# A change to a kernel

A Trainium2 kernel in raw Bass. Each change is traced through the code before it is run; then its result is given, and at the end why.

## The inputs

The reference program's inputs, by name, type and shape:

~~~text
x: float32 [32, 256, 256]
ctx_1024: float32 [32, 120, 256]
mask_S2_ik0: int32 [120]
L0_attn_Wq: float32 [256, 256]
L0_attn_bq: float32 [256]
L0_attn_Wk: float32 [256, 256]
L0_attn_bk: float32 [256]
L0_attn_Wv: float32 [256, 256]
L0_attn_bv: float32 [256]
L0_attn_Wo: float32 [256, 256]
L0_attn_bo: float32 [256]
L0_attn_Wq_lsr: float32 [16, 16, 32]
L0_attn_Wk_lsr: float32 [16, 16, 32]
L0_xattn_qkv_w: float32 [768, 256]
L0_xattn_proj_w: float32 [256, 256]
L0_xattn_proj_b: float32 [256]
L0_ffn_W_r: float32 [256, 256]
L0_ffn_W_k: float32 [256, 256]
L0_ffn_W_v: float32 [256, 256]
L0_ffn_mu_r: float32 [256]
L0_ffn_mu_k: float32 [256]
~~~

## The kernel

This version passes the check below. Parts that the changes do not touch are left out, as marked.

~~~python
from contextlib import ExitStack
import concourse.bass as bass
from concourse import mybir
F32 = mybir.dt.float32
F32R = mybir.dt.float32r
BF16 = mybir.dt.bfloat16
I32 = mybir.dt.int32
ALU = mybir.AluOpType
ACT = mybir.ActivationFunctionType
AX_X = mybir.AxisListType.X
P = 128
RING = 3
HEADS, DH, RANK = 16, 16, 32
# ... lines 14 to 16 left out
IN, SCORES, PROBS, CROSS, FFN = range(5)
LAST_SKEW = FFN
# ... lines 19 to 21 left out
class Batch:
    def __init__(self, at, skew):
        self.n = at - skew
        self.slot = self.n % RING
        self.turn = self.n // RING
    def chunks_done(self, order, c):
# ... lines 28 to 37 stand in the diff
    es = ExitStack()
    with es:
        def sb(name, shape, dt=F32):
            return es.enter_context(nc.sbuf_tensor(name, shape, dt))
        def ps(name, shape, dt=F32):
            return es.enter_context(nc.psum_tensor(name, shape, dt))
        def sem(name):
            return es.enter_context(nc.semaphore(name))
        ident = sb("ident", [P, P])
        identb = sb("identb", [P, P], BF16)
        mask_s = sb("mask_s", [P, 4, P], BF16)
        mask_t = sb("mask_t", [P, 4, P], BF16)
        ones_row = sb("ones_row", [1, P])
        neg_half = sb("neg_half", [P, NT])
# ... lines 52 to 65 stand in the diff
        bq_fold = sb("bq_fold", [P, KC])
        c1 = sb("c1", [P, C])
# ... lines 68 to 74 stand in the diff
        row_max = sb("row_max", [P, NT, 2, HEADS // 2])
        shift_parts = sb("shift_parts", [HEADS, 2, T], F32R)
        shift = shift_parts[:, 1, :].bitcast(F32)
        v_pad = [sb(f"v_pad{r}", [P, NT, HEADS, VW]) for r in range(RING)]
        p = [sb(f"p{c}", [P, 1024]) for c in range(6)]
        yu = sb("yu", [P, HEADS // 4, T])
        yu_flat = yu[:].rearrange("p a b -> p (a b)")
# ... lines 82 to 96 stand in the diff
        sum1 = sb("sum1", [P, NT, C])
        sum2 = sb("sum2", [P, NT, C])
        rows = sum2[0:1, :, :]
        sum3 = sb("sum3", [P, NT, C])
        bn = [sb(f"bn{i}", [P, NT, 6]) for i in range(3)]
# ... lines 102 to 108 left out
        x1T = sb("x1T", [P, KC, T])
# ... lines 110 to 117 left out
        x2T = sb("x2T", [P, KC, 1 + T])
# ... lines 119 to 121 left out
        k_act = [sb("k_act_" + part, [P, KC, T], F32R) for part in ("hi", "lo")]
        r_tanh = sb("r_tanh", [P, NT, C])
# ... lines 124 to 126 left out
        k_act_f32 = x1T
        x3 = sum3
        parts_dram = [[nc.dram_tensor(f"parts_dram{s}_{r}", [KC * P, 2, T], F32, kind="Internal").ap()
                       for r in range(RING)] for s in range(2)]
        ps_s = ps("ps_s", [P, 1024])
        ps_t = ps("ps_t", [P, 1024])
        ps_o = ps("ps_o", [P, NT, 512])
        ps_m = [ps(f"ps_m{i}", [P, 512]) for i in range(2)]
# ... lines 135 to 148 stand in the diff
        yu_ready = [sem(f"yu_ready{c}") for c in range(2)]
        v_ = sems("xT_lo", "yT_lo", "q_lo", "k_lo", "o_inverse", "y_ready", "shift_done", "shift_hi", "shift_lo",
                  "s2_max_done", "s2_neg_done", "s2_rec_done", "a_ready", "sum1_done", "sum2_done", "sum3_done",
                  "gated_done", "xr_ready", "xk_ready", "xk_lo", "k_act_lo")
        bn_done = [sem(f"bn_done{i}") for i in range(3)]
        mv_done = [sem(f"mv_done{i}") for i in range(3)]
        g_ = sems("x_c_ready", "x1p_ready", "dx_done", "xr_lo")
        var_done = [sem(f"var_done{i}") for i in range(3)]
        rstd_done = [sem(f"rstd_done{i}") for i in range(3)]
        neg_mean_done = [sem(f"neg_mean_done{i}") for i in range(3)]
        offset_done = [sem(f"offset_done{i}") for i in range(3)]
        x_loaded = sem("x_loaded")
# ... lines 161 to 172 stand in the diff
        consts_ready = sem("consts_ready")
        consts_step = sem("consts_step")
        dve_consts = sem("dve_consts")
        ident_ready = sem("ident_ready")
# ... lines 177 to 194 stand in the diff
            return ps_m[WHERE[what][0]]
        def bank_free(pe, what, at):
            bank, i = WHERE[what]
            users = BANK_USERS[bank]
            for back in range(1, 3 * len(users)):
                j = (i - back) % len(users)
                _, skew, read = users[j]
                at_j = at + (i - back - j) // len(users)
                if live(at_j, skew):
                    pe.wait_ge(read, Batch(at_j, skew).n + 1)
                    break
            return ps_m[bank]
# ... lines 207 to 218 left out
        def flat(t):
            return t[:].rearrange("p a b -> p (a b)")
        def live(at, skew):
            return 0 <= Batch(at, skew).n < B
        def run_steps(step, ahead=0, between=None):
            for t in range(B + LAST_SKEW + ahead):
                step(t)
                if t == 0 and between:
# ... lines 227 to 245 stand in the diff
            for i, v in enumerate((bo, proj_b)):
                sp.dma_start(rows[:, i, :], v.rearrange("(o c) -> o c", o=1)).then_inc(small_loaded, 16)
            sp.dma_start(mask_i[:], mask_in.rearrange("(m o) -> m o", o=1)).then_inc(small_loaded, 16)
# ... lines 249 to 256 stand in the diff
                at = at - 1
                b = Batch(at, IN)
                if live(at, PROBS):
                    c = Batch(at, PROBS)
                    wait(sp, v_["sum1_done"], c.n)
                    sp.dma_start(x_res[:], tokens(x, c.n).rearrange("(j p) c -> p j c", p=P)).then_inc(x_res_loaded, 16)
                if live(at, IN):
                    if b.n == 0:
                        sp.wait_ge(consts_ready, 1)
                    if b.n >= RING:
                        before_it = Batch(at - 3, IN)
                        sp.wait_ge(t_filled, before_it.chunks_done(T_ORDER, T_ORDER[-1]))
                    for s, ready, which in ((0, "q_lo", (0, 0, 1)), (1, "k_lo", (0, 1, 0))):
                        sp.wait_ge(v_[ready], b.n + 1)
                        sp.dma_start(parts_dram[s][b.slot].rearrange("(a p) w t -> p a w t", p=P), parts[s][:].bitcast(F32)) \
                            .then_inc(parts_saved[s][b.slot], 16)
                        sp.wait_ge(parts_saved[s][b.slot], b.dma_count(1))
                        for g in range(2):
                            for row, part in enumerate(which):
                                src = parts_dram[s][b.slot].rearrange("(j g d) w t -> g w d j t", g=2, d=DH)[g, part]
                                r0 = 64 * g + DH * row
                                sp.dma_start(stack[s][b.slot][r0:r0 + DH].bitcast(F32), src) \
# ... lines 279 to 286 stand in the diff
                    for g in range(2):
                        for part in range(2):
                            r0 = 64 * g + ONES_ROW + part
                            sp.dma_start(stack[0][c.slot][r0:r0 + 1].bitcast(F32),
                                         shift_parts[8 * g:8 * g + 8, part, :].bitcast(F32)).then_inc(shift_loaded[c.slot], 16)
                if live(at, FFN):
                    c = Batch(at, FFN)
                    for j in range(NT):
                        sp.wait_ge(x3_ready[j], c.n + 1)
                        sp.dma_start(tokens(out, c.n)[j * P:(j + 1) * P, :], x3[:, j, :]).then_inc(out_saved, 16)
            run_steps(step, ahead=1)
            sp.wait_ge(out_saved, 16 * NT * B)
        @block.tensor
        def _(pe):
            bank_no = [0]
# ... lines 302 to 337 stand in the diff
                                            raw["Wq"][:, a, k * P:(k + 1) * P], lsr_prod[:, a, :], start=True, stop=True)
            last.then_inc(setup_filled, 1)
            bank = setup_bank()
            for a in range(KC):
# ... lines 342 to 352 stand in the diff
                        last = nc.tensor.matmul(bank[:, k * C:(k + 1) * C], raw["Wxk"][:, a, k * P:(k + 1) * P],
                                                raw["Wxq"][:, a, :], start=(a == 0), stop=(a == KC - 1))
                last.then_inc(setup_filled, 1)
# ... lines 356 to 362 stand in the diff
                                         start=(a == 0 and e == 0), stop=False)
                nc.tensor.matmul(bank[:, 0:C], ones_row[:], rows[:, 0, :], start=False, stop=True).then_inc(setup_filled, 1)
                bank = setup_bank()
                nc.tensor.matmul(bank[:, 0:C], ones_row[:], rows[:, 1, :], start=True, stop=True).then_inc(setup_filled, 1)
                assert bank_no[0] == SETUP_TOTAL
                pe.wait_ge(setup_taken, SETUP_TOTAL)
            def turn_tiles(bank, src):
                for k in range(KC):
                    for j in range(NT):
                        last = nc.tensor.transpose(bank[:, k * T + j * P:k * T + (j + 1) * P],
                                                   src[:, j, k * P:(k + 1) * P], ident[:])
                return last
            def rows_out(bank, w, src):
                n = src.shape[-1]
                for a in range(KC):
                    for k in range(KC):
                        last = nc.tensor.matmul(bank[:, a * n:(a + 1) * n], w[:, k, a * P:(a + 1) * P], src[:, k, :],
                                                start=(k == 0), stop=(k == KC - 1))
                return last
            def tokens_out(bank, src, w, tiles=NT, rows=P):
                for j in range(tiles):
                    for k in range(KC):
                        last = nc.tensor.matmul(bank[0:rows, j * C:(j + 1) * C], src[:, k, j * P:j * P + rows], w[:, k, :],
                                                start=(k == 0), stop=(k == KC - 1))
                return last
# ... lines 388 to 403 left out
            def scores(b, c, target, free, free_count, done, left, right, mask):
                wait(pe, free, free_count)
# ... lines 406 to 427 left out
                last.then_inc(done, 1)
            def step(at):
                A, Sb, Pb, X, F = (Batch(at, s) for s in range(5))
                on = [live(at, s) for s in range(5)]
                def S(c):
                    if on[SCORES]:
                        if c == S_ORDER[0]:
                            pe.wait_ge(stack_loaded[Sb.slot], Sb.dma_count(12))
                        prev, count = before(S_ORDER, c, Sb)
                        scores(Sb, c, ps_s, max_done[prev], count, s_filled, stack[0], stack[1], mask_s)
                def Tr(c):
                    if on[PROBS]:
                        if c == T_ORDER[0]:
                            pe.wait_ge(shift_loaded[Pb.slot], Pb.dma_count(4))
                        prev, count = before(T_ORDER, c, Pb)
                        scores(Pb, c, ps_t, exp_done[prev], count, t_filled, stack[1], stack[0], mask_t)
                def PV(half):
# ... lines 445 to 447 left out
                    wait(pe, v_["y_ready"], b.n)
# ... lines 449 to 452 left out
                    for g in (2 * half, 2 * half + 1):
                        at_g = T * (g % 2)
                        for tile in range(NT):
                            for j in range(4):
                                h = 4 * g + j
                                c = 2 + g if tile == 0 else half
                                width = T - tile * P
                                at_h = column(c, h)
                                last = nc.tensor.matmul(ps_o[VW * j:VW * (j + 1), half, at_g + T - width:at_g + T],
                                                        v_pad[b.slot][:, tile, h, :], p[c][:, at_h:at_h + width],
# ... lines 463 to 472 stand in the diff
                    for i in range(NT):
                        for g in range(HEADS // 4):
                            last = nc.tensor.transpose(ps_o[:, i, g * P:(g + 1) * P], yu[:, g, i * P:(i + 1) * P], ident[:])
                    last.then_inc(filled["f_yu"], 1)
                S(0)
                Tr(0)
                if on[CROSS]:
                    bank = bank_free(pe, "yT", at)
                    pe.wait_ge(v_["y_ready"], X.n + 1)
                    turn_tiles(bank, y[:].rearrange("p j h d -> p j (h d)")).then_inc(filled["f_yT"], 1)
                S(2)
                if on[IN]:
                    bank = bank_free(pe, "q", at)
                    pe.wait_ge(v_["xT_lo"], A.n + 1)
                    rows_out_split(bank, "Wq", xT[A.slot]).then_inc(filled["f_q"], 1)
                Tr(2)
                if on[CROSS]:
                    bank = bank_free(pe, "z1", at)
                    pe.wait_ge(v_["yT_lo"], X.n + 1)
                    tokens_out_split(bank, yT, "Wo").then_inc(filled["f_z1"], 1)
                S(3)
                Tr(3)
                if on[FFN]:
                    bank = bank_free(pe, "x2T", at)
                    pe.wait_ge(a_["x2_ready"], F.n + 1)
                    turn_tiles(bank, x2).then_inc(filled["f_x2T"], 1)
                if on[IN]:
                    bank = bank_free(pe, "k", at)
                    rows_out_split(bank, "Wk", xT[A.slot]).then_inc(filled["f_k"], 1)
                S(1)
                Tr(1)
                if on[CROSS]:
                    bank = bank_free(pe, "x1T", at)
                    pe.wait_ge(a_["x1_ready"], X.n + 1)
                    turn_tiles(bank, x1).then_inc(filled["f_x1T"], 1)
                if on[SCORES]:
                    bank = bank_free(pe, "v", at)
                    pe.wait_ge(v_["xT_lo"], Sb.n + 1)
                    tokens_out_split(bank, xT[Sb.slot], "Wv").then_inc(filled["f_v"], 1)
                S(4)
                Tr(4)
                if on[CROSS]:
                    bank = bank_free(pe, "s2", at)
                    pe.wait_ge(a_["x1T_ready"], X.n + 1)
                    pe.wait_ge(a_["kxT_ready"], X.n + 1)
# ... lines 518 to 522 left out
                if on[FFN]:
                    bank = bank_free(pe, "k3", at)
                    pe.wait_ge(v_["xk_lo"], F.n + 1)
                    rows_out_split(bank, "Wkf", xk).then_inc(filled["f_k3"], 1)
                S(5)
                Tr(5)
                if on[FFN]:
                    bank = bank_free(pe, "r3", at)
                    pe.wait_ge(g_["xr_lo"], F.n + 1)
                    tokens_out_split(bank, xr, "Wr").then_inc(filled["f_r3"], 1)
                if on[CROSS]:
                    bank = bank_free(pe, "g", at)
                    pe.wait_ge(v_["a_ready"], X.n + 1)
                    for k in range(KC):
                        last = nc.tensor.matmul(bank[0:M, 0:C], a_nrm[:, k, :], wT["Wp"][:, k, :],
                                                start=(k == 0), stop=(k == KC - 1))
                    last.then_inc(filled["f_g"], 1)
                if on[SCORES]:
                    bank = bank_free(pe, "mT", at)
                    pe.wait_ge(max_done[5], Sb.n + 1)
                    for i in range(NT):
                        last = nc.tensor.transpose(bank[0:HEADS, i * P:(i + 1) * P],
# ... lines 545 to 557 stand in the diff
                    tokens_out_split(bank, k_act, "Wvf").then_inc(filled["f_v3"], 1)
                if on[CROSS]:
                    bank = bank_free(pe, "z2", at)
                    pe.wait_ge(a_["g_ready"], X.n + 1)
                    pe.wait_ge(a_["vx_ready"], X.n + 1)
                    for j in range(NT):
                        last = nc.tensor.matmul(bank[:, j * C:(j + 1) * C], vx[X.slot][:, j * P:(j + 1) * P], g_sb[:],
                                                start=True, stop=True)
                    last.then_inc(filled["f_z2"], 1)
# ... lines 567 to 577 stand in the diff
            def step(at):
                A, Sb, Pb, X, F = (Batch(at, s) for s in range(5))
                on = [live(at, s) for s in range(5)]
                def exp(c):
                    if not on[PROBS]:
                        return
                    act.wait_ge(t_filled, Pb.chunks_done(T_ORDER, c))
                    half = c if c in NARROW else (c - 2) // 2
                    wait(act, o_filled[half], Pb.n)
                    nc.scalar.activation(p[c][:], ps_t[:], ACT.Exp).then_inc(exp_done[c], 1)
                def split_hi(b, s, name, bias, what):
                    act.wait_ge(filled["f_" + what], b.n + 1)
                    prev = Batch(at - 1, IN)
                    if prev.n >= 0:
                        act.wait_ge(parts_saved[s][prev.slot], prev.dma_count(1))
# ... lines 593 to 597 left out
                def normalise(i, b, dst, src, done):
                    act.wait_ge(offset_done[i], b.n + 1)
                    for j in range(NT):
                        last = nc.scalar.activation(dst[:, j, :], src[:, j, :], ACT.Identity, bias=offset[i][:, j:j + 1],
                                                    scale=rstd[i][:, j:j + 1])
                    last.then_inc(a_[done], 1)
                def take_out(half):
                    if on[PROBS]:
                        act.wait_ge(o_filled[half], Pb.n + 1)
                        wait(act, filled["f_yu"], Pb.n)
# ... lines 608 to 616 stand in the diff
                    act.wait_ge(filled["f_yT"], X.n + 1)
                    wait(act, filled["f_z1"], X.n)
                    nc.scalar.copy(flat(yT[0]), bank_of("yT")[:]).then_inc(a_["yT_hi"], 1)
                if live(at - 1, CROSS):
                    wait(act, v_["sum3_done"], X1.n)
                    normalise(1, X1, x2, sum2, "x2_ready")
                if on[IN]:
                    split_hi(A, 0, "q_hi", [bq_fold[:, a:a + 1] for a in range(KC)], "q")
                exp(2)
                if live(at - 1, FFN):
# ... lines 627 to 630 left out
                if on[FFN]:
                    act.wait_ge(filled["f_x2T"], F.n + 1)
                    wait(act, v_["xr_ready"], F.n)
                    nc.scalar.copy(x2T[:, :, 1:1 + T], bank_of("x2T")[:].rearrange("p (a b) -> p a b", a=KC)) \
                        .then_inc(a_["x2T_ready"], 1)
# ... lines 636 to 638 left out
                if on[CROSS]:
                    wait(act, filled["f_x1T"], X.n)
                    normalise(0, X, x1, sum1, "x1_ready")
                exp(1)
                if on[FFN]:
                    act.wait_ge(v_["xk_ready"], F.n + 1)
                    wait(act, filled["f_k3"], F.n)
                    nc.scalar.copy(xk[0][:], xk_f32).then_inc(a_["xk_hi"], 1)
                if on[CROSS]:
                    act.wait_ge(filled["f_x1T"], X.n + 1)
                    wait(act, filled["f_s2"], X.n)
                    wait(act, v_["k_act_lo"], F.n)
                    nc.scalar.copy(flat(x1T), bank_of("x1T")[:]).then_inc(a_["x1T_ready"], 1)
                if on[SCORES]:
                    act.wait_ge(filled["f_v"], Sb.n + 1)
                    wait(act, o_filled[1], Sb.n - 2)
# ... lines 655 to 658 left out
                if on[FFN]:
                    act.wait_ge(v_["xr_ready"], F.n + 1)
                    wait(act, filled["f_r3"], F.n)
                    nc.scalar.copy(flat(xr[0]), flat(xr_f32)).then_inc(a_["xr_hi"], 1)
                exp(4)
                if on[CROSS]:
                    act.wait_ge(v_["s2_neg_done"], X.n + 1)
                    wait(act, v_["a_ready"], X.n)
# ... lines 667 to 670 left out
                if on[FFN]:
                    act.wait_ge(filled["f_k3"], F.n + 1)
                    wait(act, filled["f_v3"], F.n)
                    nc.scalar.activation(flat(k_act_f32), bank_of("k3")[:], ACT.Relu).then_inc(a_["k_relu_done"], 1)
# ... lines 675 to 679 left out
                if on[FFN]:
                    act.wait_ge(filled["f_r3"], F.n + 1)
                    wait(act, v_["sum3_done"], F.n)
                    nc.scalar.activation(flat(r_tanh), bank_of("r3")[:], ACT.Tanh, scale=0.5) \
                        .then_inc(a_["r_tanh_done"], 1)
                if on[FFN]:
                    act.wait_ge(a_["k_act_ready"], F.n + 1)
                    wait(act, filled["f_v3"], F.n)
                    nc.scalar.copy(flat(k_act[0]), flat(k_act_f32)).then_inc(a_["k_act_hi"], 1)
                if on[CROSS]:
                    act.wait_ge(filled["f_g"], X.n + 1)
                    wait(act, filled["f_z2"], X.n)
# ... lines 692 to 701 stand in the diff
                    wait(act, filled["f_s2"], Pb.n - 2)
                    nc.scalar.copy(flat(kxT[Pb.slot]), bank_of("kx")[:, 0:KC * M]).then_inc(a_["kxT_ready"], 1)
                if on[PROBS]:
                    act.wait_ge(filled["f_vx"], Pb.n + 1)
                    wait(act, filled["f_z2"], Pb.n - 2)
                    nc.scalar.copy(vx[Pb.slot][:], bank_of("vx")[0:M, 0:C]).then_inc(a_["vx_ready"], 1)
            act.wait_ge(setup_taken, SETUP_FIRST)
            run_steps(step, ahead=1)
        @block.vector
        def _(dve):
            taken, splits = [0], [0]
            def setup_take():
# ... lines 714 to 727 stand in the diff
            for r in range(RING):
                nc.vector.memset(v_pad[r][:, :, :, DH:VW], 0.0).then_inc(v_zeroed, 1)
# ... lines 730 to 765 stand in the diff
                on = [live(at, s) for s in range(5)]
                def row_maxima(c):
                    if not on[SCORES]:
                        return
                    dve.wait_ge(s_filled, Sb.chunks_done(S_ORDER, c))
                    if c == S_ORDER[0]:
                        wait(dve, filled["f_mT"], Sb.n)
# ... lines 773 to 786 left out
                def stats(i, b, src, summed):
                    dve.wait_ge(summed, b.n + 1)
                    wait(dve, mv_done[i], b.n)
# ... lines 790 to 793 left out
                    wait(dve, offset_done[i], b.n)
# ... lines 795 to 798 left out
                def attention_out():
# ... lines 800 to 803 left out
                    wait(dve, filled["f_yT"], X.n)
# ... lines 805 to 808 left out
                def mix(dst, mu, ready):
                    for k in range(KC):
                        last = nc.vector.scalar_tensor_tensor(dst[:, k, :], dx[:, k, :], cols[:, mu, k:k + 1],
                                                              x2T[:, k, 0:T], op0=ALU.mult, op1=ALU.add)
                    last.then_inc(v_[ready], 1)
                def low_of(value, t, hi, lo):
                    dve.wait_ge(a_[hi], F.n + 1)
                    nc.vector.tensor_tensor(t[1][:], value[:], t[0][:].bitcast(F32), ALU.subtract).then_inc(v_[lo], 1)
                def turned_lo(b, what, dst, used):
                    dve.wait_ge(a_[what + "_hi"], b.n + 1)
                    wait(dve, *used)
# ... lines 820 to 826 stand in the diff
                if live(at - 1, FFN):
                    stats(2, Batch(at - 1, FFN), sum3, v_["sum3_done"])
                if on[CROSS]:
                    turned_lo(X, "yT", yT, (filled["f_z1"], X.n))
                row_maxima(2)
                if on[IN]:
                    split_lo(A, 0, "q_hi", "q_lo", [bq_fold[:, a:a + 1] for a in range(KC)], "q")
                if on[CROSS]:
                    dve.wait_ge(filled["f_z1"], X.n + 1)
                    dve.wait_ge(g_["x_c_ready"], X.n + 1)
                    wait(dve, a_["x1_ready"], X.n)
                    nc.vector.tensor_tensor(flat(sum1), bank_of("z1")[:], flat(x_res), ALU.add) \
                        .then_inc(v_["sum1_done"], 1)
# ... lines 840 to 852 left out
                if on[CROSS]:
                    dve.wait_ge(filled["f_s2"], X.n + 1)
                    wait(dve, v_["s2_neg_done"], X.n)
                    nc.vector.tensor_reduce(s2_max[:], bank_of("s2")[:, 0:NT * M].rearrange("p (j m) -> p j m", j=NT),
                                            AX_X, ALU.max).then_inc(v_["s2_max_done"], 1)
                    dve.wait_ge(v_["s2_max_done"], X.n + 1)
                    wait(dve, a_["a_exp_done"], X.n)
                    nc.vector.tensor_scalar(s2_neg[:], s2_max[:], -XSCALE, None, ALU.mult) \
                        .then_inc(v_["s2_neg_done"], 1)
                if on[CROSS]:
                    dve.wait_ge(a_["a_exp_done"], X.n + 1)
                    wait(dve, v_["a_ready"], X.n)
                    nc.vector.reciprocal(s2_rec[:], s2_sum[:]).then_inc(v_["s2_rec_done"], 1)
                    dve.wait_ge(v_["s2_rec_done"], X.n + 1)
                    wait(dve, filled["f_g"], X.n)
# ... lines 868 to 871 left out
                if on[SCORES]:
                    dve.wait_ge(filled["f_mT"], Sb.n + 1)
                    prev = Batch(at - 1, SCORES)
                    if prev.n >= 0:
                        dve.wait_ge(shift_loaded[prev.slot], prev.dma_count(4))
                    nc.vector.tensor_scalar(shift, bank_of("mT")[0:HEADS, 0:T], -1.0, None, ALU.mult) \
                        .then_inc(v_["shift_done"], 1)
                if on[FFN]:
                    low_of(k_act_f32, k_act, "k_act_hi", "k_act_lo")
                if on[SCORES]:
                    dve.wait_ge(v_["shift_done"], Sb.n + 1)
                    nc.vector.tensor_copy(shift_parts[:, 0, :], shift).then_inc(v_["shift_hi"], 1)
                    dve.wait_ge(v_["shift_hi"], Sb.n + 1)
                    nc.vector.tensor_tensor(shift_parts[:, 1, :], shift, shift_parts[:, 0, :].bitcast(F32),
                                            ALU.subtract).then_inc(v_["shift_lo"], 1)
                if on[FFN]:
                    dve.wait_ge(filled["f_v3"], F.n + 1)
                    dve.wait_ge(a_["r_tanh_done"], F.n + 1)
                    nc.vector.scalar_tensor_tensor(flat(gated), flat(r_tanh), 1.0, bank_of("v3")[:],
                                                   op0=ALU.add, op1=ALU.mult).then_inc(v_["gated_done"], 1)
                if on[CROSS]:
                    dve.wait_ge(filled["f_z2"], X.n + 1)
                    dve.wait_ge(g_["x1p_ready"], X.n + 1)
                    wait(dve, a_["x2_ready"], X.n)
                    nc.vector.tensor_tensor(flat(sum2), bank_of("z2")[:], flat(x1p), ALU.add) \
                        .then_inc(v_["sum2_done"], 1)
                if on[FFN]:
                    dve.wait_ge(v_["gated_done"], F.n + 1)
                    wait(dve, out_saved, F.n * (16 * NT))
# ... lines 901 to 906 left out
        def _(pool):
            done = [0]
            def link(ins):
                done[0] += 1
                ins.then_inc(consts_step, 1)
                pool.wait_ge(consts_step, done[0])
            g = nc.gpsimd
            link(g.memset(ident[:], 0.0))
            g.affine_select(out=ident[:], in_=ident[:], compare_op=ALU.not_equal, fill=1.0, base=0,
                            pattern=[[-1, P]], channel_multiplier=1).then_inc(ident_ready, 1)
            pool.wait_ge(ident_ready, 1)
# ... lines 918 to 935 left out
            g.memset(x2T[:, :, 0:1], 0.0).then_inc(consts_ready, 1)
            pool.wait_ge(setup_taken, SETUP_TOTAL)
            def inverse_deviation(i, b):
                pool.wait_ge(mv_done[i], b.n + 1)
                wait(pool, (a_["x1_ready"], a_["x2_ready"], x3_ready[1])[i], b.n)
# ... lines 941 to 947 left out
            def step(at):
                A, Sb, Pb, X, F = (Batch(at, s) for s in range(5))
# ... lines 950 to 958 left out
                if on[FFN]:
                    pool.wait_ge(a_["x2T_ready"], F.n + 1)
                    wait(pool, v_["xr_ready"], F.n)
                    g.tensor_tensor(dx[:], x2T[:, :, 1:1 + T], x2T[:, :, 0:T], ALU.subtract) \
                        .then_inc(g_["dx_done"], 1)
                if on[FFN]:
                    pool.wait_ge(a_["xr_hi"], F.n + 1)
                    g.tensor_tensor(xr[1][:], xr_f32[:], xr[0][:].bitcast(F32), ALU.subtract) \
                        .then_inc(g_["xr_lo"], 1)
                if on[CROSS]:
                    pool.wait_ge(a_["x1_ready"], X.n + 1)
                    pool.wait_ge(filled["f_x1T"], X.n + 1)
                    g.tensor_tensor(x1p[:], x1[:], pb_rep[:].unsqueeze(1).to_broadcast([P, NT, C]), ALU.add) \
                        .then_inc(g_["x1p_ready"], 1)
# ... lines 973 to 983 stand in the diff
    from concourse import mybir as _mybir
# ... lines 985 to 992 stand in the diff
    args.append(nc.dram_tensor("out_x", shape, _mybir.dt.float32, kind="ExternalOutput").ap())
    decoder_layer(nc, *args)
    r = run_bass_kernel_spmd(nc, [arrays], core_ids=[0])
    return r.results[0]["out_x"]
~~~

## The check

Each version is built for the chip and then run in the instruction-level simulator with its race detector on. The run must end, and the outputs must be finite and agree with the reference within bounds. A version can fail by a data race, a semaphore race, a deadlock, NaN or inf, wrong values, a read of memory that it has not written, or a refusal by the build. The simulator fills memory that was never written with NaN and refuses most reads of bytes that still belong to an earlier tile.

## Change 1, to the kernel above

~~~diff
--- before.py
+++ after.py
@@ -28,10 +28,10 @@
         return len(order) * self.n + order.index(c) + 1
     def dma_count(self, dmas):
         return (self.turn + 1) * (16 * dmas)
-def decoder_layer(nc, x, ctx_in, mask_in, Wq, bq, Wk, bk, Wv, bv, Wo, bo, Wq_lsr, Wk_lsr,
-                  qkv_w, proj_w, proj_b, W_r, W_k, W_v, mu_r, mu_k, out):
+def decoder_layer(nc, x, x_turned, ctx_turned, mask_in, Wq, bq, WkT, bk, WvT, bv, WoT, bo, Wq_lsr_turned, Wk_lsr_turned,
+                  Wxq, Wxk, WxvT, WpT, proj_b, WrT, WkfT, WvfT, mu_r, mu_k, out):
     B, T, C = x.shape
-    M = ctx_in.shape[1]
+    M = ctx_turned.shape[2]
     NT, KC = T // P, C // P
     XSCALE = float(C // XATTN_HEADS) ** -0.5
     assert NT == 2 and KC == 2 and M <= P and C == HEADS * DH
@@ -52,14 +52,13 @@
         eps = sb("eps", [P, NT])
         minus_one = sb("minus_one", [P, NT])
         pause = sb("pause", [P, 1])
-        raw_names = ["Wk", "Wq", "Wv", "Wo", "Wxv", "Wp", "Wr", "Wkf", "Wvf", "Wxq", "Wxk"]
-        raw_dram = {"Wq": Wq, "Wk": Wk, "Wv": Wv, "Wo": Wo, "Wxq": qkv_w[0:C, :], "Wxk": qkv_w[C:2 * C, :],
-                    "Wxv": qkv_w[2 * C:3 * C, :], "Wp": proj_w, "Wr": W_r, "Wkf": W_k, "Wvf": W_v}
-        turned_names = ["Wk", "Wv", "Wo", "Wxv", "Wp", "Wr", "Wkf", "Wvf"]
-        SPLIT = ("Wq", "Wk", "Wv", "Wo", "Wr", "Wkf", "Wvf")
-        wT = {n: sb("T_" + n, [P, KC, C]) for n in turned_names if n not in SPLIT}
-        w_hi = {n: sb("hi_" + n, [P, KC, C], F32R) for n in SPLIT}
-        w_lo = {n: sb("lo_" + n, [P, KC, C], F32R) for n in SPLIT}
+        raw_names = ["Wq", "Wk", "Wv", "Wo", "Wr", "Wkf", "Wvf", "Wxq", "Wxk"]
+        weight_dram = {"Wq": Wq, "Wk": WkT, "Wv": WvT, "Wo": WoT, "Wxq": Wxq, "Wxk": Wxk, "Wxv": WxvT, "Wp": WpT,
+                       "Wr": WrT, "Wkf": WkfT, "Wvf": WvfT}
+        SPLIT = ("Wk", "Wv", "Wo", "Wr", "Wkf", "Wvf")
+        wT = {n: sb("T_" + n, [P, KC, C]) for n in ("Wxv", "Wp")}
+        w_hi = {n: sb("hi_" + n, [P, KC, C], F32R) for n in ("Wq",) + SPLIT}
+        w_lo = {n: sb("lo_" + n, [P, KC, C], F32R) for n in ("Wq",) + SPLIT}
         wx_fold = sb("wx_fold", [P, KC, C])
         cols = sb("cols", [P, 5, KC])
         BQ, BK, BV, MUR, MUK = range(5)
@@ -68,7 +67,7 @@
         pb_rep = sb("pb_rep", [P, C])
         mask_i = sb("mask_i", [M, 1], I32)
         keep = sb("keep", [M, 1])
-        x_in = sb("x_in", [P, NT, C])
+        x_in = sb("x_in", [P, KC, T])
         xT = [[sb(f"xT_{part}{r}", [P, KC, T], F32R) for part in ("hi", "lo")] for r in range(RING)]
         parts = [sb(f"parts{s}", [P, KC, 2, T], F32R) for s in range(2)]
         stack = [[sb(f"stack{s}_{r}", [P, HEADS // 2, T], F32R) for r in range(RING)] for s in range(2)]
@@ -82,15 +81,13 @@
         lsrT = yu_flat[0:RANK, 0:512].rearrange("r (s a p) -> r s a p", s=2, a=KC)
         lsr_prod = yu_flat[:, 512:768].rearrange("p (a b) -> p a b", a=KC)
         bv_rep = yu_flat[:, 768:1024].rearrange("p (a b) -> p a b", a=KC)
-        lsr = p[5][:, 512:640].rearrange("p (s a r) -> p s a r", s=2, a=KC)
         block_diag = p[5][:, 640:768]
         raw = {n: p[i // 2][:, 512 * (i % 2):512 * (i % 2) + 512].rearrange("p (a c) -> p a c", a=KC)
                for i, n in enumerate(raw_names)}
         o_rec = sb("o_rec", [P, NT, HEADS])
         y = sb("y", [P, NT, HEADS, DH])
         yT = [sb("yT_" + part, [P, KC, T], F32R) for part in ("hi", "lo")]
-        ctx_sb = sb("ctx_sb", [M, C])
-        ctxT = sb("ctxT", [P, KC, M])
+        ctxT = [sb(f"ctxT{r}", [P, KC, M]) for r in range(2)]
         kxT = [sb(f"kxT{r}", [P, KC, M]) for r in range(RING)]
         vx = [sb(f"vx{r}", [M, C]) for r in range(RING)]
         x_res = sb("x_res", [P, NT, C])
@@ -135,14 +132,14 @@
         setup_banks = [t for w in (ps_s, ps_t) for t in (w[:, 0:512], w[:, 512:1024])] + [ps_o[:, 0, :], ps_o[:, 1, :]]
         def sems(*names):
             return {n: sem(n) for n in names}
-        filled = sems(*["f_" + n for n in ("xT", "q", "k", "v", "mT", "yT", "z1", "x1T", "s2", "g", "z2", "ctxT",
+        filled = sems(*["f_" + n for n in ("q", "k", "v", "mT", "yT", "z1", "x1T", "s2", "g", "z2",
                                            "kx", "vx", "x2T", "k3", "r3", "v3", "yu")])
         s_filled, t_filled = sem("s_filled"), sem("t_filled")
         o_filled = [sem(f"o_filled{c}") for c in range(2)]
         exp_done = [sem(f"exp_done{c}") for c in range(6)]
         a_ = sems("xT_hi", "q_hi", "k_hi", "v_ready", "yT_hi", "x1T_ready", "a_exp_done", "g_ready",
                   "vx_ready", "x2T_ready", "k_relu_done", "r_tanh_done", "k_act_ready", "xk_hi", "xr_hi", "k_act_hi",
-                  "ctxT_ready", "kxT_ready",
+                  "kxT_ready",
                   "x1_ready", "x2_ready")
         x3_ready = [sem(f"x3_ready{j}") for j in range(NT)]
         max_done = [sem(f"max_done{c}") for c in range(6)]
@@ -161,12 +158,13 @@
         parts_saved = [[sem(f"parts_saved{s}_{r}") for r in range(RING)] for s in range(2)]
         stack_loaded = [sem(f"stack_loaded{r}") for r in range(RING)]
         shift_loaded = [sem(f"shift_loaded{r}") for r in range(RING)]
-        ctx_loaded = sem("ctx_loaded")
+        ctx_loaded = [sem(f"ctx_loaded{r}") for r in range(2)]
         x_res_loaded = sem("x_res_loaded")
         out_saved = sem("out_saved")
         loaded_first, loaded_rest = sem("loaded_first"), sem("loaded_rest")
-        raw_loaded = {n: (loaded_first, 16 * 2) if i < 2 else (loaded_rest, 16 * (len(raw_names) - 2))
-                      for i, n in enumerate(raw_names)}
+        weight_names = raw_names + ["Wxv", "Wp"]
+        weight_loaded = {n: (loaded_first, 16 * 2) if i < 2 else (loaded_rest, 16 * (len(weight_names) - 2))
+                         for i, n in enumerate(weight_names)}
         lsr_loaded = sem("lsr_loaded")
         bias_loaded = sem("bias_loaded")
         small_loaded = sem("small_loaded")
@@ -177,18 +175,19 @@
         block_diag_ready = sem("block_diag_ready")
         v_zeroed = sem("v_zeroed")
         w_split = sem("w_split")
+        w_ready = sem("w_ready")
         setup_filled = sem("setup_filled")
         setup_taken = sem("setup_taken")
         def wait(eng, s, count):
             if count > 0:
                 eng.wait_ge(s, count)
         BANK_USERS = [
-            [("xT", IN, v_["xT_lo"]), ("z1", CROSS, v_["sum1_done"]), ("x2T", FFN, a_["x2T_ready"]),
+            [("q", IN, v_["q_lo"]), ("x2T", FFN, a_["x2T_ready"]),
              ("x1T", CROSS, a_["x1T_ready"]), ("s2", CROSS, a_["a_exp_done"]), ("r3", FFN, a_["r_tanh_done"]),
-             ("mT", SCORES, v_["shift_done"]), ("v3", FFN, v_["gated_done"]), ("kx", PROBS, a_["kxT_ready"])],
-            [("yT", CROSS, v_["yT_lo"]), ("q", IN, v_["q_lo"]), ("k", IN, v_["k_lo"]),
+             ("mT", SCORES, v_["shift_done"]), ("z2", CROSS, v_["sum2_done"]), ("vx", PROBS, a_["vx_ready"])],
+            [("yT", CROSS, v_["yT_lo"]), ("z1", CROSS, v_["sum1_done"]), ("k", IN, v_["k_lo"]),
              ("v", SCORES, a_["v_ready"]), ("k3", FFN, a_["k_relu_done"]), ("g", CROSS, a_["g_ready"]),
-             ("ctxT", PROBS, a_["ctxT_ready"]), ("z2", CROSS, v_["sum2_done"]), ("vx", PROBS, a_["vx_ready"])],
+             ("v3", FFN, v_["gated_done"]), ("kx", PROBS, a_["kxT_ready"])],
         ]
         WHERE = {u[0]: (bank, i) for bank in range(2) for i, u in enumerate(BANK_USERS[bank])}
         def bank_of(what):
@@ -227,19 +226,20 @@
                     between()
         @block.sync
         def _(sp):
-            sp.dma_start(lsr[:, 0], Wq_lsr.rearrange("(a h) d r -> (h d) a r", a=KC)).then_inc(lsr_loaded, 16)
-            sp.dma_start(lsr[:, 1], Wk_lsr.rearrange("(a h) d r -> (h d) a r", a=KC)).then_inc(lsr_loaded, 16)
+            for i, v in enumerate((Wq_lsr_turned, Wk_lsr_turned)):
+                sp.dma_start(lsrT[:, i], v.rearrange("r (a h) d -> r a (h d)", a=KC)).then_inc(lsr_loaded, 16)
             def load_weight(n):
-                sp.dma_start(raw[n], raw_dram[n].rearrange("(a p) c -> p a c", p=P)).then_inc(raw_loaded[n][0], 16)
+                dst = raw[n] if n in raw else wT[n][:]
+                sp.dma_start(dst, weight_dram[n].rearrange("(a p) c -> p a c", p=P)).then_inc(weight_loaded[n][0], 16)
             def load_column(i, v, loaded):
                 with nc.allow_non_contiguous_dma(reason="256 values to a column"):
                     sp.dma_start(cols[:, i, :], v.rearrange("(a p) -> p a", p=P)).then_inc(loaded, 16)
-            for n in raw_names[:2]:
+            for n in weight_names[:2]:
                 load_weight(n)
-            sp.dma_start(x_in[:], x[0, :, :].rearrange("(j p) c -> p j c", p=P)).then_inc(x_loaded, 16)
+            sp.dma_start(x_in[:], x_turned[0, :, :].rearrange("(k p) t -> p k t", p=P)).then_inc(x_loaded, 16)
             load_column(BQ, bq, bias_loaded)
             load_column(BK, bk, bias_loaded)
-            for n in raw_names[2:]:
+            for n in weight_names[2:]:
                 load_weight(n)
             for i, v in ((BV, bv), (MUR, mu_r), (MUK, mu_k)):
                 load_column(i, v, small_loaded)
@@ -249,8 +249,8 @@
             def tokens(ap, n):
                 return ap[n, :, :]
             def load_x(b):
-                wait(sp, filled["f_xT"], b.n)
-                sp.dma_start(x_in[:], tokens(x, b.n).rearrange("(j p) c -> p j c", p=P)).then_inc(x_loaded, 16)
+                wait(sp, v_["xT_lo"], b.n)
+                sp.dma_start(x_in[:], tokens(x_turned, b.n).rearrange("(k p) t -> p k t", p=P)).then_inc(x_loaded, 16)
             def step(at):
                 if live(at, IN) and at > 0:
                     load_x(Batch(at, IN))
@@ -279,8 +279,9 @@
                                     .then_inc(stack_loaded[b.slot], 16)
                 if live(at, SCORES):
                     c = Batch(at, SCORES)
-                    wait(sp, filled["f_ctxT"], c.n)
-                    sp.dma_start(ctx_sb[:], tokens(ctx_in, c.n)).then_inc(ctx_loaded, 16)
+                    wait(sp, filled["f_vx"], c.n - 1)
+                    sp.dma_start(ctxT[c.n % 2][:], tokens(ctx_turned, c.n).rearrange("(k p) m -> p k m", p=P)) \
+                        .then_inc(ctx_loaded[c.n % 2], 16)
                 if live(at, SCORES):
                     c = Batch(at, SCORES)
                     sp.wait_ge(v_["shift_lo"], c.n + 1)
@@ -302,36 +303,17 @@
             def setup_bank():
                 n = bank_no[0]
                 bank_no[0] += 1
-                if n >= len(setup_banks):
-                    pe.wait_ge(setup_taken, n + 1 - len(setup_banks))
-                return setup_banks[n % len(setup_banks)]
-            pe.wait_ge(ident_ready, 1)
+                return setup_banks[n]
             pe.wait_ge(lsr_loaded, 32)
             bank = setup_bank()
-            for s in range(2):
-                for a in range(KC):
-                    i = s * KC + a
-                    last = nc.tensor.transpose(bank[0:RANK, i * P:(i + 1) * P], lsr[:, s, a, :], ident[:])
-            last.then_inc(setup_filled, 1)
-            def turn_weight(n):
-                bank = setup_bank()
-                pe.wait_ge(*raw_loaded[n])
-                for k in range(KC):
-                    for a in range(KC):
-                        last = nc.tensor.transpose(bank[:, k * C + a * P:k * C + (a + 1) * P],
-                                                   raw[n][:, a, k * P:(k + 1) * P], ident[:])
-                last.then_inc(setup_filled, 1)
-            turn_weight("Wk")
-            bank = setup_bank()
-            pe.wait_ge(setup_taken, 1)
             for a in range(KC):
                 last = nc.tensor.matmul(bank[:, a * P:(a + 1) * P], lsrT[:, 0, a, :], lsrT[:, 1, a, :],
                                         start=True, stop=True)
             last.then_inc(setup_filled, 1)
-            pe.wait_ge(*raw_loaded["Wq"])
+            pe.wait_ge(*weight_loaded["Wq"])
             pe.wait_ge(bias_loaded, 16 * 2)
             bank = setup_bank()
-            pe.wait_ge(setup_taken, 3)
+            pe.wait_ge(setup_taken, 1)
             for k in range(KC):
                 for a in range(KC):
                     last = nc.tensor.matmul(bank[:, k * C + a * P:k * C + (a + 1) * P],
@@ -342,11 +324,9 @@
                 last = nc.tensor.matmul(bank[:, a:a + 1], lsr_prod[:, a, :], cols[:, BQ, a:a + 1], start=True, stop=True)
             last.then_inc(setup_filled, 1)
             pe.wait_ge(setup_taken, SETUP_FIRST)
+            pe.wait_ge(w_ready, 1)
             def other_weights():
-                for n in turned_names[1:]:
-                    turn_weight(n)
-                for n in ("Wxq", "Wxk"):
-                    pe.wait_ge(*raw_loaded[n])
+                pe.wait_ge(*weight_loaded["Wxk"])
                 bank = setup_bank()
                 for k in range(KC):
                     for a in range(KC):
@@ -356,7 +336,7 @@
                 bank = setup_bank()
                 pe.wait_ge(dve_consts, 1)
                 pe.wait_ge(consts_ready, 1)
-                pe.wait_ge(setup_taken, 7)
+                pe.wait_ge(w_ready, len(SPLIT))
                 for a in range(KC):
                     for e, part in enumerate((w_hi["Wo"], w_lo["Wo"])):
                         nc.tensor.matmul(bank[:, 0:C], bv_rep[:, a, :], part[:, a, :].bitcast(F32),
@@ -463,10 +443,6 @@
                                                         start=(tile == 0 and g == 2 * half), stop=(tile == 1),
                                                         skip_group_check=True)
                     last.then_inc(o_filled[half], 1)
-                if on[IN]:
-                    bank = bank_free(pe, "xT", at)
-                    pe.wait_ge(x_loaded, (A.n + 1) * 16)
-                    turn_tiles(bank, x_in).then_inc(filled["f_xT"], 1)
                 if on[CROSS]:
                     pe.wait_ge(yu_ready[0], X.n + 1)
                     pe.wait_ge(yu_ready[1], X.n + 1)
@@ -545,13 +521,6 @@
                                                    row_max[:, i].rearrange("p g j -> p (g j)"), ident[:])
                     last.then_inc(filled["f_mT"], 1)
                 PV(0)
-                if on[PROBS]:
-                    bank = bank_free(pe, "ctxT", at)
-                    pe.wait_ge(ctx_loaded, (Pb.n + 1) * 16)
-                    for k in range(KC):
-                        last = nc.tensor.transpose(bank[:, k * M:(k + 1) * M], ctx_sb[:, k * P:(k + 1) * P],
-                                                   ident[0:M, 0:M])
-                    last.then_inc(filled["f_ctxT"], 1)
                 if on[FFN]:
                     bank = bank_free(pe, "v3", at)
                     pe.wait_ge(v_["k_act_lo"], F.n + 1)
@@ -567,11 +536,11 @@
                 PV(1)
                 if on[PROBS]:
                     bank = bank_free(pe, "kx", at)
-                    pe.wait_ge(a_["ctxT_ready"], Pb.n + 1)
-                    rows_out(bank, wx_fold, ctxT).then_inc(filled["f_kx"], 1)
+                    pe.wait_ge(ctx_loaded[Pb.n % 2], (Pb.n // 2 + 1) * 16)
+                    rows_out(bank, wx_fold, ctxT[Pb.n % 2]).then_inc(filled["f_kx"], 1)
                 if on[PROBS]:
                     bank = bank_free(pe, "vx", at)
-                    tokens_out(bank, ctxT, wT["Wxv"], tiles=1, rows=M).then_inc(filled["f_vx"], 1)
+                    tokens_out(bank, ctxT[Pb.n % 2], wT["Wxv"], tiles=1, rows=M).then_inc(filled["f_vx"], 1)
             run_steps(step, between=other_weights)
         @block.scalar
         def _(act):
@@ -608,9 +577,9 @@
                         nc.scalar.copy(yu_flat[:, half * 512:(half + 1) * 512], ps_o[:, half, :]) \
                             .then_inc(yu_ready[half], 1)
                 if on[IN]:
-                    act.wait_ge(filled["f_xT"], A.n + 1)
+                    act.wait_ge(x_loaded, (A.n + 1) * 16)
                     wait(act, filled["f_v"], A.n - 2)
-                    nc.scalar.copy(flat(xT[A.slot][0]), bank_of("xT")[:]).then_inc(a_["xT_hi"], 1)
+                    nc.scalar.copy(flat(xT[A.slot][0]), flat(x_in)).then_inc(a_["xT_hi"], 1)
                 X1, F1 = Batch(at - 1, CROSS), Batch(at - 1, FFN)
                 exp(0)
                 if on[CROSS]:
@@ -692,10 +661,6 @@
                     nc.scalar.activation(g_sb[:], bank_of("g")[0:M, 0:C], ACT.Copy, scale=keep[:]) \
                         .then_inc(a_["g_ready"], 1)
                 take_out(0)
-                if on[PROBS]:
-                    act.wait_ge(filled["f_ctxT"], Pb.n + 1)
-                    wait(act, filled["f_vx"], Pb.n)
-                    nc.scalar.copy(flat(ctxT), bank_of("ctxT")[:, 0:KC * M]).then_inc(a_["ctxT_ready"], 1)
                 take_out(1)
                 if on[PROBS]:
                     act.wait_ge(filled["f_kx"], Pb.n + 1)
@@ -714,14 +679,15 @@
                 n = taken[0]
                 dve.wait_ge(setup_filled, n + 1)
                 taken[0] += 1
-                return setup_banks[n % len(setup_banks)]
-            def split_bank(n):
-                bank = setup_take()
-                nc.vector.tensor_copy(flat(w_hi[n]), bank).then_inc(w_split, 1)
+                return setup_banks[n]
+            def split(n, value, done):
+                nc.vector.tensor_copy(flat(w_hi[n]), value).then_inc(w_split, 1)
                 splits[0] += 1
                 dve.wait_ge(w_split, splits[0])
-                nc.vector.tensor_tensor(flat(w_lo[n]), bank, flat(w_hi[n]).bitcast(F32), ALU.subtract) \
-                    .then_inc(setup_taken, 1)
+                nc.vector.tensor_tensor(flat(w_lo[n]), value, flat(w_hi[n]).bitcast(F32), ALU.subtract).then_inc(done, 1)
+            def split_loaded(n):
+                dve.wait_ge(*weight_loaded[n])
+                split(n, raw[n].rearrange("p a c -> p (a c)"), w_ready)
             def copy_bank(dst):
                 bank = setup_take()
                 nc.vector.tensor_copy(dst, bank[:, 0:dst.shape[-1]]).then_inc(setup_taken, 1)
@@ -730,36 +696,33 @@
             dve.wait_ge(v_zeroed, RING)
             for r in range(RING):
                 nc.vector.memset(v_pad[r][:, :, :, DH:DH + 1], 1.0).then_inc(v_zeroed, 1)
-            dve.wait_ge(ident_ready, 1)
-            bank = setup_take()
-            nc.vector.tensor_copy(yu_flat[0:RANK, 0:512], bank[0:RANK, :]).then_inc(setup_taken, 1)
-            split_bank("Wk")
             bank = setup_take()
             dve.wait_ge(block_diag_ready, 1)
             for a in range(KC):
                 last = nc.vector.scalar_tensor_tensor(lsr_prod[:, a, :], bank[:, a * P:(a + 1) * P], float(RANK) ** -0.5,
                                                       block_diag, op0=ALU.mult, op1=ALU.mult)
             last.then_inc(setup_taken, 1)
-            split_bank("Wq")
+            split_loaded("Wk")
+            split("Wq", setup_take(), setup_taken)
             copy_bank(bq_fold[:])
             assert taken[0] == SETUP_FIRST
             dve.wait_ge(setup_taken, SETUP_FIRST)
+            dve.wait_ge(w_ready, 1)
             def other_weights():
                 dve.wait_ge(small_loaded, 16 * 6)
                 nc.vector.tensor_scalar(keep[:], mask_i[:], 0.0, None, ALU.not_equal)
+                dve.wait_ge(ident_ready, 1)
                 for a in range(KC):
                     last = nc.vector.tensor_scalar(bv_rep[:, a, :], ident[:], 0.0, cols[:, BV, a:a + 1], ALU.mult, ALU.add)
                 last.then_inc(dve_consts, 1)
-                for n in turned_names[1:]:
-                    if n in SPLIT:
-                        split_bank(n)
-                    else:
-                        copy_bank(flat(wT[n]))
+                for n in SPLIT[1:]:
+                    split_loaded(n)
                 copy_bank(flat(wx_fold))
                 copy_bank(c1[:])
                 copy_bank(pb_rep[:])
                 assert taken[0] == SETUP_TOTAL
                 dve.wait_ge(setup_taken, SETUP_TOTAL)
+                dve.wait_ge(w_ready, len(SPLIT))
                 dve.wait_ge(consts_ready, 1)
             def step(at):
                 A, Sb, Pb, X, F = (Batch(at, s) for s in range(5))
@@ -820,7 +783,10 @@
                     nc.vector.tensor_tensor(flat(dst[1]), bank_of(what)[:], flat(dst[0]).bitcast(F32), ALU.subtract) \
                         .then_inc(v_[what + "_lo"], 1)
                 if on[IN]:
-                    turned_lo(A, "xT", xT[A.slot], (filled["f_v"], A.n - 2))
+                    dve.wait_ge(a_["xT_hi"], A.n + 1)
+                    wait(dve, filled["f_v"], A.n - 2)
+                    nc.vector.tensor_tensor(flat(xT[A.slot][1]), flat(x_in), flat(xT[A.slot][0]).bitcast(F32),
+                                            ALU.subtract).then_inc(v_["xT_lo"], 1)
                 if on[CROSS]:
                     attention_out()
                 row_maxima(0)
@@ -973,11 +939,17 @@
                 if on[CROSS]:
                     inverse_deviation(1, X)
             run_steps(step, ahead=1)
-SETUP_FIRST = 5
-SETUP_TOTAL = SETUP_FIRST + 7 + 3
-_INS = ['x', 'ctx_1024', 'mask_S2_ik0', 'L0_attn_Wq', 'L0_attn_bq', 'L0_attn_Wk', 'L0_attn_bk', 'L0_attn_Wv',
-        'L0_attn_bv', 'L0_attn_Wo', 'L0_attn_bo', 'L0_attn_Wq_lsr', 'L0_attn_Wk_lsr', 'L0_xattn_qkv_w',
-        'L0_xattn_proj_w', 'L0_xattn_proj_b', 'L0_ffn_W_r', 'L0_ffn_W_k', 'L0_ffn_W_v', 'L0_ffn_mu_r', 'L0_ffn_mu_k']
+SETUP_FIRST = 3
+SETUP_TOTAL = SETUP_FIRST + 3
+_INS = {'x': ('x', None), 'x_turned': ('x', (0, 2, 1)), 'ctx_turned': ('ctx_1024', (0, 2, 1)),
+        'mask': ('mask_S2_ik0', None), 'Wq': ('L0_attn_Wq', None), 'bq': ('L0_attn_bq', None),
+        'WkT': ('L0_attn_Wk', (1, 0)), 'bk': ('L0_attn_bk', None), 'WvT': ('L0_attn_Wv', (1, 0)),
+        'bv': ('L0_attn_bv', None), 'WoT': ('L0_attn_Wo', (1, 0)), 'bo': ('L0_attn_bo', None),
+        'Wq_lsr_turned': ('L0_attn_Wq_lsr', (2, 0, 1)), 'Wk_lsr_turned': ('L0_attn_Wk_lsr', (2, 0, 1)),
+        'Wxq': ('L0_xattn_qkv_w', None, 0), 'Wxk': ('L0_xattn_qkv_w', None, 1), 'WxvT': ('L0_xattn_qkv_w', (1, 0), 2),
+        'WpT': ('L0_xattn_proj_w', (1, 0)), 'proj_b': ('L0_xattn_proj_b', None), 'WrT': ('L0_ffn_W_r', (1, 0)),
+        'WkfT': ('L0_ffn_W_k', (1, 0)), 'WvfT': ('L0_ffn_W_v', (1, 0)), 'mu_r': ('L0_ffn_mu_r', None),
+        'mu_k': ('L0_ffn_mu_k', None)}
 def kernel(**inputs):
     import numpy as np
     import concourse.bacc as bacc
@@ -985,8 +957,11 @@
     from concourse.bass_utils import run_bass_kernel_spmd
     nc = bacc.Bacc("TRN2", target_bir_lowering=False, num_devices=1)
     arrays, args = {}, []
-    for name in _INS:
-        a = np.ascontiguousarray(inputs[name])
+    for name, (source, axes, *third) in _INS.items():
+        a = np.asarray(inputs[source])
+        if third:
+            a = a[256 * third[0]:256 * third[0] + 256]
+        a = np.ascontiguousarray(a if axes is None else np.transpose(a, axes))
         arrays[f"in_{name}"] = a
         args.append(nc.dram_tensor(f"in_{name}", a.shape, _mybir.dt.from_np(a.dtype), kind="ExternalInput").ap())
     shape = np.shape(inputs['x'])
~~~

### Trace

1. The hunks in order.
 - Signature: turned inputs; `M = ctx_turned.shape[2]`.
 - Names: `raw_names` falls to 9; `Wxv` and `Wp` load straight into `wT`.
 - `x_in` becomes `[P, KC, T]`; `lsr` goes; `ctx_sb` goes and `ctxT` gets two slots.
 - Semaphores: `f_xT`, `f_ctxT`, `ctxT_ready` go; `ctx_loaded` becomes two; `w_ready` is new.
 - `BANK_USERS`: `xT` and `ctxT` go; `q`, `z1`, `z2`, `vx`, `v3`, `kx` are regrouped.
 - SP: `lsrT`, `x_in` and `ctxT` loads.
 - PE: setup transposes, `xT` and `ctxT` turns go; six setup banks, no wrap.
 - ACT: `xT` hi reads `x_in`; the `ctxT` copy goes.
 - DVE: `split`, `split_loaded`, `xT` lo from `x_in`; `ident_ready` wait moves.
 - Constants 3 and 6; `_INS` becomes a dict.

2. Do arguments and layouts match? `_INS` runs x, x_turned, ctx_turned, mask, Wq, bq, WkT, bk, WvT, bv, WoT, bo, two lsr, Wxq, Wxk, WxvT, WpT, proj_b, WrT, WkfT, WvfT, mu_r, mu_k, which is the signature's order, with `out` appended. For `Wxq`, `third` is `[0]`, a non-empty list, so rows 0:256 are taken; `WxvT` takes 512:768 and then turns. The old transpose put `raw[:, a, kP:]` turned at `k*C + a*P`, so `wT[p,k,c] = W[c, kP+p]`; loading W^T by `"(a p) c -> p a c"` gives the same. `Wq`, `Wxq`, `Wxk` stay unturned, as their matmuls read `raw`. The lsr input, axes (2,0,1), is `[32,16,16]`; `"r (a h) d -> r a (h d)"` gives `[32,2,128]`, the shape of `lsrT[:, i]`, equal to the old transpose of `(h d), r`.

3. Do setup counts close? PE takes banks 0 (lsr product), 1 (`Wq`), 2 (`bq_fold`), then 3 (`wx_fold`), 4 (`c1`), 5 (`pb_rep`): six, and `setup_banks` has 4 + 2 = 6. DVE takes `lsr_prod` at n=0, `split("Wq", setup_take(), setup_taken)` at 1, `copy_bank(bq_fold[:])` at 2: 3 = `SETUP_FIRST`, then three more: 6 = `SETUP_TOTAL`. Both asserts hold. `setup_taken` has a DVE increment per bank; PE's `wait_ge(setup_taken, 1)` can only be met by `lsr_prod`, since the `Wq` bank is filled after it.

4. Is there a setup cycle? DVE runs `lsr_prod`, waits `weight_loaded["Wk"]` = (`loaded_first`, 32), splits `Wk`, then takes bank 1. PE needs `loaded_first` 32, `bias_loaded` 32 and `setup_taken` 1. No backward edge. `loaded_rest` is 16*(11-2) = 144; `weight_names[2:]` issues nine DMAs. In `other_weights` DVE finishes five splits, `w_ready` 2..6, before the first `copy_bank`; PE's `w_ready` wait for 6 precedes only `c1`. Those splits need nothing from PE except its step 0 work. It closes.

5. Are `w_hi`/`w_lo` ready at first use? Step 0 uses `Wq` (`setup_taken` 3) and `Wk` (`w_ready` 1). DVE's `w_split` wait orders hi before lo, and lo raises `w_ready`, so hi is covered. `Wv` and the rest are used after PE waited `w_ready` 6. `wT["Wxv"]` and `wT["Wp"]` are DMA-written; PE waited `weight_loaded["Wxk"]`, the full 144, which covers every DMA counted there.

6. Can `exp` overwrite a raw weight? Nine names fill `p[0]` to `p[4][:, 0:512]`; `block_diag` stays at `p[5][640:768]`. `exp(c)` waits `t_filled` for a PROBS batch, first at step 2, after PE waited `w_ready` 6 and `setup_taken` 6. All DVE raw reads precede `w_ready`, and PE's own reads precede `setup_taken` 6. `lsrT` in `yu_flat[0:32, 0:512]` does not meet `lsr_prod` (512:768) or `bv_rep` (768:1024); ACT writes `yu` only after `o_filled`, later still.

7. Who still needs `ident_ready`? PE's first transpose is now after step 0, and `other_weights` has `pe.wait_ge(consts_ready, 1)`; Pool waits `ident_ready` before `consts_ready`. DVE reads `ident` for `bv_rep` after the new `dve.wait_ge(ident_ready, 1)`. Ordered.

8. Is `x_in` free when reloaded? ACT waits `x_loaded` 16(n+1) and copies to `xT[slot][0]`; DVE waits `xT_hi` n+1, subtracts, raises `xT_lo`. `load_x` waits `xT_lo` b.n, so for batch 1 both reads of batch 0 are done. One DMA is in flight on `x_loaded`. Hang? SP at step n waits for the head of DVE's step n-1; ACT's part there needs `x_in` of batch n-1, loaded at the head of SP step n-1, and what DVE's step n-2 needs from SP is issued by SP step n-2. No cycle. Both DVE inputs are `[P, ...]` from partition 0, so the quadrant warning of the Trainium skill's VectorE page does not apply. Slot reuse: `f_v` A.n-2 means batch A.n-3 is consumed, the ring-3 occupant.

9. Is the `ctxT` pair ordered? Load c waits `f_vx` c.n-1, so batch c.n-2, the slot's previous occupant, has been read by `kx` and `vx`; the Trainium skill's TensorE page states that matmuls complete in program order, so the last `vx` matmul covers `kx`. First trips: batches 0 and 1 wait nothing; batch 2 waits `f_vx` 1 and PE then waits (2//2+1)*16 = 32 on `ctx_loaded[0]`. Each slot's semaphore has one DMA outstanding. SP step s loads batch s-2 and waits for `f_vx` of batch s-4, PE step s-2; PE step s reads batch s-2. No cycle.

10. Does `BANK_USERS` follow PE's order? PE issues yT, q, z1, x2T, k, x1T, v, s2, k3, r3, g, mT, v3, z2, kx, vx. Bank 0 lists q, x2T, x1T, s2, r3, mT, z2, vx; bank 1 lists yT, z1, k, v, k3, g, v3, kx. Both are subsequences. A middle step: q waits `vx_ready` of the step before; k waits `sum1_done`, which DVE raises after `f_z1`, before k; x2T waits `q_lo`; v3 waits `g_ready`, which ACT raises after `f_g` and before `take_out(0)`; z2 waits `shift_done`, before `f_v3` on DVE; kx waits `gated_done`; vx waits `sum2_done`, which needs `f_z2`, already issued. Each points to earlier PE work. Step 0 has only q and k in separate banks; the search then finds nobody live. Step 1's mT waits q's `q_lo`.

11. Did a removed wait carry another order? ACT's `f_xT` wait implied older PE work done. The printed ACT writes carry their own: `o_filled` for `p`, `f_v` for `xT`, `f_s2` for `kxT`, `f_z2` for `vx`, `f_yu` for `yu`. PE's `yu` transposes into `ps_o` wait both `yu_ready`. The opening waits of `PV` and of `attention_out` are partly left out; the printed `y_ready` wait orders PV after the take-out chain.

12. Does space grow? `ctxT` gains KC*M*4 = 8M bytes (at most 1024) and `ctx_sb` frees 1024. Other sizes are equal. Semaphores fall by one.

13. No fault was found. The riskiest new access is the reload of the single `x_in`, now read by both ACT and DVE; `wait(sp, v_["xT_lo"], b.n)` closes it. The regrouped banks come next, closed by the order in step 10. A pass is forecast, with some doubt left for partly hidden lines.

Verdict before the run: it passes the check (chance of passing: 88 in 100).

### Result

The version passed the check. It also gave the right result on a Trainium2 chip.

## Why change 1 passed

A near version failed with a semaphore race:

~~~text
SemaphoreRace: PE (I-10329) waits for semaphore $212 ctx_loaded >= 496, which can be met by SP (I-1118) (incremented it to 496) and also by SP (I-1131) (incremented it to 512): on hardware the wait may pass after either.
~~~

From that version to this one:

~~~diff
--- before.py
+++ after.py
@@ -159,5 +159,5 @@
         stack_loaded = [sem(f"stack_loaded{r}") for r in range(RING)]
         shift_loaded = [sem(f"shift_loaded{r}") for r in range(RING)]
-        ctx_loaded = sem("ctx_loaded")
+        ctx_loaded = [sem(f"ctx_loaded{r}") for r in range(2)]
         x_res_loaded = sem("x_res_loaded")
         out_saved = sem("out_saved")
@@ -282,5 +282,5 @@
                     wait(sp, filled["f_vx"], c.n - 1)
                     sp.dma_start(ctxT[c.n % 2][:], tokens(ctx_turned, c.n).rearrange("(k p) m -> p k m", p=P)) \
-                        .then_inc(ctx_loaded, 16)
+                        .then_inc(ctx_loaded[c.n % 2], 16)
                 if live(at, SCORES):
                     c = Batch(at, SCORES)
@@ -537,5 +537,5 @@
                 if on[PROBS]:
                     bank = bank_free(pe, "kx", at)
-                    pe.wait_ge(ctx_loaded, (Pb.n + 1) * 16)
+                    pe.wait_ge(ctx_loaded[Pb.n % 2], (Pb.n // 2 + 1) * 16)
                     rows_out(bank, wx_fold, ctxT[Pb.n % 2]).then_inc(filled["f_kx"], 1)
                 if on[PROBS]:
~~~

The easiest place to break was the reload of the doubled `ctxT`. `wait(sp, filled["f_vx"], c.n - 1)` lets load n start once batch n-2 is consumed, so the loads of batches 30 and 31 can be in flight together.

In the near version both raised one `ctx_loaded`. PE's wait for batch 30 is `(Pb.n + 1) * 16` = 496, and the message names SP increments to 496 and to 512 as both able to meet it. The rule is in the message, and the Trainium skill's DMA page gives the mechanism: a DMA's 16 counts come from engines that finish independently, so a later load's counts can fill an earlier wait. It asks for one semaphore per in-flight slot.

The passing version does that with `ctx_loaded[c.n % 2]`. Batch 30 waits for (30//2+1)*16 = 256 on semaphore 0, while batch 31 counts on semaphore 1. The next increment of semaphore 0 would be batch 32's load, which would need `f_vx` at 31. PE reaches that only after its own wait for batch 30, so just one load can meet the wait.

This version's chip result was right; no chip run of the near version is shown.

The trace in hindsight. The forecast was right. Step 9 decided it: "Each slot's semaphore has one DMA outstanding" is the property that the near version lacked.

Step 4 is false in "PE's `w_ready` wait for 6 precedes only `c1`": the `pb_rep` matmul follows that wait on PE too. No cycle results, because on DVE all five splits come before the first `copy_bank` of `other_weights`.

Step 13 ranked the single `x_in` as riskiest, while the near version failed at `ctxT`. Step 11 rested partly on left-out lines of `PV` and `attention_out`; the pass settles that doubt for this run.

To carry over. When a DMA-loaded buffer goes from one slot to two so that loads can overlap, check that each slot has its own completion semaphore and that the wait count is recomputed per slot. With one semaphore for both slots, a free-slot wait alone does not stop a later load's increments from meeting an earlier wait.
